# A change to a kernel

A Trainium2 kernel in Tile. Each change is traced through the code before it is run; then its result is given, and at the end why.

## The inputs

From the reference program:

~~~python
kernel_name = 'mk_perceiver_d1_seqx_r2_420c5b'
~~~

The reference program's inputs, by name, type and shape:

~~~text
x: float32 [8, 64, 512]
ctx_1024: float32 [8, 1601, 512]
L0_xattn_Wq: float32 [512, 512]
L0_xattn_Wk: float32 [512, 512]
L0_xattn_Wv: float32 [512, 512]
L0_xattn_gru_wih: float32 [1536, 512]
L0_xattn_gru_whh: float32 [1536, 512]
L0_xattn_gru_bih: float32 [1536]
L0_xattn_gru_bhh: float32 [1536]
L0_xattn_slot_norm_w: float32 [512]
L0_xattn_input_norm_w: float32 [512]
L0_attn_Wqkv: float32 [1536, 512]
L0_attn_bqkv: float32 [1536]
L0_attn_Wo: float32 [512, 512]
L0_attn_bo: float32 [512]
L0_ffn_router_w: float32 [512, 8]
L0_ffn_router_b: float32 [8]
L0_ffn_routed_w1: float32 [8, 512, 256]
L0_ffn_routed_w3: float32 [8, 512, 256]
L0_ffn_routed_w2: float32 [8, 256, 512]
L0_ffn_shared_w1: float32 [2, 512, 256]
L0_ffn_shared_w3: float32 [2, 512, 256]
L0_ffn_shared_w2: float32 [2, 256, 512]
~~~

## The kernel

This version passes the check below.

~~~python
from contextlib import ExitStack
import concourse.bass as bass
import concourse.tile as tile
from concourse import mybir
from concourse.bass import ts
from concourse.masks import make_identity
from concourse._compat import with_exitstack
F32 = mybir.dt.float32
I32 = mybir.dt.int32
AF = mybir.ActivationFunctionType
ALU = mybir.AluOpType
AX = mybir.AxisListType
P = 128
D = 512
DC = D // P
B, S = 8, 64
NPAIR = B * S // P
M = 1601
MT = 12
TAIL = M - MT * P
NMT = MT + 1
ITERS = 3
HEADS, HD = 16, 32
E, E_SH, HF = 8, 2, 256
RSQRT_SEED = 0x5F3759DF
@with_exitstack
def perceiver_kernel(
    ctx: ExitStack,
    tc: tile.TileContext,
    x, ctxp, wq, wk, wv, wihT, whhT, bih, bhh, snw, inw,
    wqkvT, bqkv, woT, bo,
    rw, rb, w1, w3, w2, sw1, sw3, sw2,
    out,
):
    nc = tc.nc
    const = ctx.enter_context(tc.tile_pool(name="const", bufs=1))
    big = ctx.enter_context(tc.tile_pool(name="big", bufs=19))
    tails = ctx.enter_context(tc.tile_pool(name="tails", bufs=2))
    small = ctx.enter_context(tc.tile_pool(name="small", bufs=3))
    ps = ctx.enter_context(tc.tile_pool(name="ps", bufs=8, space=bass.MemoryType.PSUM))
    phase = ctx.enter_context(ExitStack())
    def phase_pool(name):
        phase.close()
        return phase.enter_context(tc.tile_pool(name=name, bufs=1, reuse_waits="tile"))
    def chunk(name):
        return big.tile([P, 2048], F32, tag="chunk", name=name)
    def chunk3(name, a=DC):
        return chunk(name).rearrange("p (a f) -> p a f", a=a)
    def bank(name):
        return ps.tile([P, 512], F32, tag="bank", name=name)
    copies = [0]
    def evacuate(dst, src):
        copies[0] += 1
        if copies[0] % 2:
            nc.vector.tensor_copy(dst, src)
        else:
            nc.scalar.copy(dst, src)
    def rsqrt(dst, v, n, name):
        nc.vector.tensor_scalar(
            dst.bitcast(I32), v.bitcast(I32), 1, None, ALU.logical_shift_right
        )
        nc.vector.tensor_scalar(
            dst.bitcast(I32), dst.bitcast(I32), -1.0, float(RSQRT_SEED), ALU.mult, ALU.add
        )
        t = small.tile([P, 16], F32, tag="newton", name=f"newton_{name}")[:, :n]
        for _ in range(4):
            nc.vector.tensor_mul(t, dst, dst)
            nc.vector.scalar_tensor_tensor(t, t, -0.5, v, ALU.mult, ALU.mult)
            nc.vector.scalar_tensor_tensor(dst, t, 1.5, dst, ALU.add, ALU.mult)
    ident = const.tile([P, P], F32, name="ident")
    make_identity(nc, ident)
    ones = const.tile([P, 1], F32, name="ones")
    nc.gpsimd.memset(ones, 1.0)
    def transpose4(src, name, rows=P):
        pt = bank(f"tr_{name}").rearrange("p (c m) -> p c m", c=DC)
        for c in range(DC):
            nc.tensor.transpose(pt[:, c, :rows], src[:rows, ts(c, P)], ident[:rows, :rows])
        return pt[:, :, :rows]
    xall = const.tile([P, NPAIR, D], F32, name="xall")
    nc.sync.dma_start(xall, x.rearrange("(t p) d -> p t d", p=P))
    def load_w(src, j, name, eng=None):
        t = chunk3(name)
        (eng or nc.scalar).dma_start(
            t, src[:, ts(j, 512)].rearrange("(c p) f -> p c f", p=P)
        )
        return t
    wq_s, wk_s, wv_s = (load_w(w, 0, n) for w, n in ((wq, "wq"), (wk, "wk"), (wv, "wv")))
    snw_s = const.tile([P, DC], F32, name="snw_s")
    inw_s = const.tile([P, DC], F32, name="inw_s")
    with nc.allow_non_contiguous_dma(reason="two short vectors onto partitions"):
        nc.gpsimd.dma_start(snw_s, snw.rearrange("(c p) -> p c", p=P))
        nc.gpsimd.dma_start(inw_s, inw.rearrange("(c p) -> p c", p=P))
    qscale = const.tile([P, DC], F32, name="qscale")
    nc.vector.tensor_scalar_mul(qscale, inw_s, float(D) ** -0.5)
    b_i = const.tile([P, 3 * D], F32, name="b_i")
    b_hn = const.tile([P, D], F32, name="b_hn")
    nc.gpsimd.dma_start(b_i, bih.partition_broadcast(P))
    nc.gpsimd.dma_start(b_hn, bhh[2 * D :].partition_broadcast(P))
    b_h = chunk("b_h")[:, : 2 * D]
    nc.gpsimd.dma_start(b_h, bhh[: 2 * D].partition_broadcast(P))
    nc.vector.tensor_add(b_i[:, : 2 * D], b_i[:, : 2 * D], b_h)
    def matmul4(dst, lhsT, rhs, start=True, stop=True):
        for c in range(DC):
            nc.tensor.matmul(
                dst, lhsT=lhsT(c), rhs=rhs(c),
                start=start and c == 0, stop=stop and c == DC - 1,
            )
    wqk = chunk3("wqk")
    for dc in range(DC):
        pw = bank(f"pwqk_{dc}")
        matmul4(pw, lambda c: wq_s[:, c, ts(dc, P)], lambda c: wk_s[:, c, :])
        nc.vector.tensor_scalar_mul(wqk[:, dc, :], pw, snw_s[:, dc : dc + 1])
    wvi = []
    for j in range(3):
        wih_s = load_w(wihT, j, f"wih_{j}")
        t = chunk3(f"wvi_{j}")
        for dc in range(DC):
            pw = bank(f"pwvi_{j}_{dc}")
            matmul4(pw, lambda c: wv_s[:, c, ts(dc, P)], lambda c: wih_s[:, c, :])
            nc.vector.tensor_scalar_mul(t[:, dc, :], pw, inw_s[:, dc : dc + 1])
        wvi.append(t)
    whh_s = [load_w(whhT, j, f"whh_{j}") for j in range(3)]
    def layernorm(src, name, n=1):
        mv = small.tile([P, NPAIR, 2], F32, tag="mv", name=f"mv_{name}")
        for i in range(n):
            st = small.tile([P, 6], F32, tag="bnst", name=f"bnst_{name}_{i}")
            nc.vector.bn_stats(st, src[:, i, :])
            nc.vector.bn_aggr(mv[:, i, :], st)
        v = small.tile([P, NPAIR], F32, tag="lnv", name=f"lnv_{name}")[:, :n]
        r = small.tile([P, NPAIR], F32, tag="lnr", name=f"lnr_{name}")[:, :n]
        nc.vector.tensor_scalar_add(v, mv[:, :n, 1], 1e-5)
        rsqrt(r, v, n, f"ln_{name}")
        return mv, r
    def normalised(dst, src, mv, r, i):
        nc.vector.tensor_scalar(
            dst, src, mv[:, i, 0:1], r[:, i : i + 1], ALU.subtract, ALU.mult
        )
    mv0, r0 = layernorm(xall, "in", NPAIR)
    work = phase_pool("slot_work")
    for t in range(NPAIR):
        pn, pnT = [], []
        for j in range(2):
            b = 2 * t + j
            rows = ctxp[b, : MT * P, :].rearrange("(p i) d -> p i d", i=MT)
            nat = []
            for k in range(3):
                c = chunk3(f"pn_{b}_{k}")
                nc.sync.dma_start(c, rows[:, 4 * k : 4 * k + 4, :])
                nat += [c[:, i, :] for i in range(4)]
            tl = tails.tile([P, D], F32, tag="tail", name=f"pn_{b}_tail")
            nc.gpsimd.memset(tl, 0.0)
            nc.sync.dma_start(tl[:TAIL, :], ctxp[b, MT * P :, :])
            nat.append(tl)
            ss = small.tile([P, NMT], F32, tag="pss", name=f"pss_{b}", bufs=2)
            for i in range(NMT):
                junk = work.tile([P, D], F32, tag="junk", name=f"junk_{b}_{i}")
                nc.scalar.activation(junk, nat[i], AF.Square, accum_out=ss[:, i : i + 1])
            nc.vector.tensor_scalar(ss, ss, 1.0 / D, 1e-6, ALU.mult, ALU.add)
            ri = small.tile([P, NMT], F32, tag="pri", name=f"pri_{b}", bufs=2)
            rsqrt(ri, ss, NMT, f"p_{b}")
            trT = [chunk3(f"pnT_{b}_{k}") for k in range(3)]
            trT.append(
                tails.tile([P, DC, P], F32, tag="tailT", name=f"pnT_{b}_tail")
            )
            tr = []
            for i in range(NMT):
                nc.vector.tensor_scalar_mul(nat[i], nat[i], ri[:, i : i + 1])
                dst = trT[i // 4][:, :, ts(i % 4, P)]
                evacuate(dst, transpose4(nat[i], f"p_{b}_{i}"))
                tr.append(dst)
            pn.append(nat)
            pnT.append(tr)
        slots = work.tile([P, D], F32, tag="slots", name=f"slots_{t}_0", bufs=2)
        normalised(slots, xall[:, t, :], mv0, r0, t)
        for it in range(ITERS):
            n = f"{t}_{it}"
            ss = small.tile([P, 1], F32, tag="sss", name=f"sss_{n}")
            junk = work.tile([P, D], F32, tag="junk", name=f"junk_{n}")
            nc.scalar.activation(junk, slots, AF.Square, accum_out=ss)
            nc.vector.tensor_scalar(ss, ss, 1.0 / D, 1e-6, ALU.mult, ALU.add)
            ri = small.tile([P, 1], F32, tag="sri", name=f"sri_{n}")
            rsqrt(ri, ss, 1, f"s_{n}")
            sn = work.tile([P, D], F32, tag="nat", name=f"sn_{n}", bufs=2)
            nc.vector.tensor_scalar_mul(sn, slots, ri)
            sT = work.tile([P, DC, P], F32, tag="sT", name=f"sT_{n}")
            nc.scalar.copy(sT, transpose4(slots, f"s_{n}"))
            snT = work.tile([P, DC, P], F32, tag="aT", name=f"snT_{n}", bufs=2)
            nc.vector.tensor_copy(snT, transpose4(sn, f"sn_{n}"))
            pq = bank(f"pq_{n}").rearrange("p (c m) -> p c m", c=DC)
            for dc in range(DC):
                matmul4(
                    pq[:, dc, :], lambda c: wqk[:, c, ts(dc, P)], lambda c: snT[:, c, :]
                )
            qT = work.tile([P, DC, P], F32, tag="qT", name=f"qT_{n}")
            nc.vector.tensor_mul(qT, pq, qscale.unsqueeze(2).to_broadcast([P, DC, P]))
            att = []
            for j in range(2):
                e = work.tile([P, NMT, S], F32, tag="wide", name=f"e_{n}_{j}", bufs=2)
                halves = ((0, 8), (8, NMT))
                scs = []
                for lo, hi in halves:
                    sc = bank(f"sc_{n}_{j}_{lo}").rearrange("p (i k) -> p i k", k=S)
                    for i in range(lo, hi):
                        matmul4(
                            sc[:, i - lo, :],
                            lambda c: pnT[j][i][:, c, :],
                            lambda c: qT[:, c, ts(j, S)],
                        )
                    scs.append(sc)
                mx = small.tile([P, NMT], F32, tag="mx", name=f"mx_{n}_{j}")
                for (lo, hi), sc in zip(halves, scs):
                    nc.vector.reduce_max(mx[:, lo:hi], sc[:, : hi - lo, :], axis=AX.X)
                    nc.vector.tensor_sub(
                        e[:, lo:hi, :], sc[:, : hi - lo, :],
                        mx[:, lo:hi].unsqueeze(2).to_broadcast([P, hi - lo, S]),
                    )
                    nc.scalar.activation(e[:, lo:hi, :], e[:, lo:hi, :], AF.Exp)
                sm = small.tile([P, NMT], F32, tag="sm", name=f"sm_{n}_{j}")
                nc.vector.reduce_sum(sm, e, axis=AX.X)
                nc.vector.reciprocal(sm, sm)
                nc.vector.tensor_mul(e, e, sm.unsqueeze(2).to_broadcast([P, NMT, S]))
                att.append(e)
            pr, pz, phn = (bank(f"{g}_{n}") for g in ("pr", "pz", "phn"))
            for j, pg in enumerate((pr, pz, phn)):
                matmul4(
                    pg, lambda c: sT[:, c, :], lambda c: whh_s[j][:, c, :], stop=j == 2
                )
            pu = bank(f"pu_{n}")
            pc = bank(f"pc_{n}")
            for i in range(NMT):
                k = P if i < MT else TAIL
                for j in range(2):
                    h = slice(j * S, (j + 1) * S)
                    nc.tensor.matmul(
                        pu[h, :], lhsT=att[j][:k, i, :], rhs=pn[j][i][:k, :],
                        start=i == 0, stop=i == MT,
                    )
                    nc.tensor.matmul(
                        pc[h, 0:1], lhsT=att[j][:k, i, :], rhs=ones[:k, :],
                        start=i == 0, stop=i == MT,
                    )
            cs = small.tile([P, 1], F32, tag="cs", name=f"cs_{n}")
            nc.vector.tensor_scalar_add(cs, pc[:, 0:1], 1e-6)
            nc.vector.reciprocal(cs, cs)
            upd = work.tile([P, D], F32, tag="nat", name=f"upd_{n}", bufs=2)
            nc.vector.tensor_scalar_mul(upd, pu, cs)
            uT = work.tile([P, DC, P], F32, tag="aT", name=f"uT_{n}", bufs=2)
            nc.vector.tensor_copy(uT, transpose4(upd, f"u_{n}"))
            pxn = bank(f"pxn_{n}")
            for j, pg in enumerate((pr, pz, pxn)):
                matmul4(
                    pg, lambda c: uT[:, c, :], lambda c: wvi[j][:, c, :], start=j == 2
                )
            rz = work.tile([P, 2, D], F32, tag="wide", name=f"rz_{n}", bufs=2)
            nn = work.tile([P, 2, D], F32, tag="wide", name=f"nn_{n}", bufs=2)
            u, v = nn[:, 0, :], nn[:, 1, :]
            nc.vector.tensor_add(u, phn, b_hn)
            nc.vector.tensor_add(rz[:, 0, :], pr, b_i[:, :D])
            nc.scalar.activation(rz[:, 0, :], rz[:, 0, :], AF.Tanh, scale=0.5)
            nc.vector.tensor_add(rz[:, 1, :], pz, b_i[:, D : 2 * D])
            nc.scalar.activation(rz[:, 1, :], rz[:, 1, :], AF.Tanh, scale=0.5)
            nc.vector.tensor_add(v, pxn, b_i[:, 2 * D :])
            nc.vector.scalar_tensor_tensor(u, rz[:, 0, :], 1.0, u, ALU.add, ALU.mult)
            nc.vector.scalar_tensor_tensor(v, u, 0.5, v, ALU.mult, ALU.add)
            nc.scalar.activation(v, v, AF.Tanh)
            nc.vector.tensor_sub(u, slots, v)
            nc.vector.scalar_tensor_tensor(u, rz[:, 1, :], 1.0, u, ALU.add, ALU.mult)
            slots = work.tile([P, D], F32, tag="slots", name=f"slots_{t}_{it + 1}", bufs=2)
            nc.vector.scalar_tensor_tensor(slots, u, 0.5, v, ALU.mult, ALU.add)
        nc.vector.tensor_add(xall[:, t, :], xall[:, t, :], slots)
    wqkv_s = [load_w(wqkvT, j, f"wqkv_{j}", nc.sync) for j in range(3)]
    wo_s = load_w(woT, 0, "wo", nc.sync)
    bqkv_b = chunk("bqkv_b")
    nc.sync.dma_start(bqkv_b[:, : 3 * D], bqkv.partition_broadcast(P))
    bo_b = bqkv_b[:, 3 * D :]
    nc.sync.dma_start(bo_b, bo.partition_broadcast(P))
    rw_s = const.tile([P, DC, E], F32, name="rw_s")
    nc.sync.dma_start(rw_s, rw.rearrange("(c p) e -> p c e", p=P))
    rb_b = const.tile([P, E], F32, name="rb_b")
    nc.sync.dma_start(rb_b, rb.partition_broadcast(P))
    work = phase_pool("attn_work")
    NI = 8
    A = 4
    scale = float(HD) ** -0.5
    mv1, r1 = layernorm(xall, "att", NPAIR)
    for tp in range(NPAIR // 2):
        psc = [
            bank(f"psc_{tp}_{q}").rearrange("p (i t) -> p i t", t=64) for q in range(4)
        ]
        vn = []
        for h in range(2):
            t = 2 * tp + h
            hx = work.tile([P, D], F32, tag="nat", name=f"ha_{t}")
            normalised(hx, xall[:, t, :], mv1, r1, t)
            hT = work.tile([P, DC, P], F32, tag="aT", name=f"haT_{t}")
            evacuate(hT, transpose4(hx, f"ha_{t}"))
            heads = chunk(f"heads_{t}")
            tr = []
            for j in range(3):
                pp = bank(f"pqkv_{t}_{j}")
                matmul4(pp, lambda c: hT[:, c, :], lambda c: wqkv_s[j][:, c, :])
                nat = work.tile([P, D], F32, tag="junk", name=f"qkv_{t}_{j}", bufs=2)
                nc.vector.tensor_add(nat, pp, bqkv_b[:, ts(j, D)])
                blk = work.tile([P, D], F32, tag="blk", name=f"qkvT_{t}_{j}", bufs=2)
                nc.vector.transpose(blk, nat)
                re = heads[:, ts(j, D)].rearrange("p (i g a) -> p i g a", i=NI, a=A)
                nc.gpsimd.tensor_copy(
                    re.rearrange("p i g a -> p g i a"),
                    blk.rearrange("p (g i a) -> p g i a", g=HEADS, a=A),
                )
                tr.append(re.rearrange("p i g a -> p i (g a)"))
            qT, kT, vT = tr
            for i in range(NI):
                for q in range(4):
                    r = slice(q * 32, (q + 1) * 32)
                    nc.tensor.matmul(
                        psc[q][h * 64 : h * 64 + 64, i, :],
                        lhsT=qT[r, i, :], rhs=kT[r, i, :], start=True, stop=True,
                    )
            pv = bank(f"pv_{t}").rearrange("p (i c) -> p i c", i=4)
            for ip in range(4):
                nc.tensor.transpose(
                    pv[:, ip, :],
                    vT[:, 2 * ip : 2 * ip + 2, :].rearrange("p i s -> p (i s)"),
                    ident,
                )
            v = work.tile([P, 4, P], F32, tag="vn", name=f"vn_{t}", bufs=2)
            evacuate(v, pv)
            vn.append(v)
        po = [
            bank(f"po_{tp}_{par}").rearrange("p (h s) -> p h s", h=2) for par in range(2)
        ]
        for q in range(4):
            mx = small.tile([P, NI], F32, tag="amx", name=f"amx_{tp}_{q}")
            nc.vector.reduce_max(mx, psc[q], axis=AX.X)
            e = work.tile([P, NI, 64], F32, tag="ae", name=f"ae_{tp}_{q}", bufs=2)
            nc.vector.tensor_sub(e, psc[q], mx.unsqueeze(2).to_broadcast([P, NI, 64]))
            nc.scalar.activation(e, e, AF.Exp, scale=scale)
            sm = small.tile([P, NI], F32, tag="asm", name=f"asm_{tp}_{q}")
            nc.vector.reduce_sum(sm, e, axis=AX.X)
            nc.vector.reciprocal(sm, sm)
            nc.vector.tensor_mul(e, e, sm.unsqueeze(2).to_broadcast([P, NI, 64]))
            pt = bank(f"pat_{tp}_{q}").rearrange("p (i s) -> p i s", i=4)
            for ip in range(4):
                nc.tensor.transpose(
                    pt[:, ip, :],
                    e[:, 2 * ip : 2 * ip + 2, :].rearrange("p i s -> p (i s)"),
                    ident,
                )
            eT = work.tile([P, 4, P], F32, tag="aeT", name=f"aeT_{tp}_{q}", bufs=2)
            evacuate(eT, pt)
            for ip in range(4):
                for h in range(2):
                    for par in range(2):
                        r = slice(par * 64, par * 64 + 64)
                        nc.tensor.matmul(
                            po[par][q * 32 : q * 32 + 32, h, ts(ip, 64)],
                            lhsT=vn[h][r, ip, ts(q, 32)],
                            rhs=eT[r, ip, ts(h, 64)],
                            start=True, stop=True,
                        )
        for h in range(2):
            t = 2 * tp + h
            oT = work.tile([P, HEADS, 4, 2, A], F32, tag="junk", name=f"oT_{t}", bufs=2)
            for par in range(2):
                nc.vector.tensor_copy(
                    oT[:, :, :, par, :].rearrange("p g i a -> p i g a"),
                    po[par][:, h, :].rearrange("p (i g a) -> p i g a", i=4, a=A),
                )
            on = work.tile([P, D], F32, tag="nat", name=f"on_{t}")
            nc.vector.transpose(on, oT.rearrange("p g i r a -> p (g i r a)"))
            onT = work.tile([P, DC, P], F32, tag="aT", name=f"onT_{t}")
            evacuate(onT, transpose4(on, f"on_{t}"))
            pp = bank(f"pwo_{t}")
            matmul4(pp, lambda c: onT[:, c, :], lambda c: wo_s[:, c, :])
            nc.gpsimd.tensor_add(xall[:, t, :], xall[:, t, :], bo_b)
            nc.vector.tensor_add(xall[:, t, :], pp, xall[:, t, :])
    work = phase_pool("ffn_work")
    NT = NPAIR * P
    hT = chunk3("hT")
    lg = small.tile([P, NPAIR, E], F32, tag="lg", name="lg", bufs=1)
    mv2, r2 = layernorm(xall, "ffn", NPAIR)
    for t in range(NPAIR):
        hx = work.tile([P, D], F32, tag="nat", name=f"hf_{t}")
        normalised(hx, xall[:, t, :], mv2, r2, t)
        evacuate(hT[:, :, ts(t, P)], transpose4(hx, f"hf_{t}"))
        pl = bank(f"pl_{t}")
        matmul4(pl[:, :E], lambda c: hT[:, c, ts(t, P)], lambda c: rw_s[:, c, :])
        nc.vector.tensor_add(lg[:, t, :], pl[:, :E], rb_b)
    def e_tile(name):
        return small.tile([P, NPAIR, E], F32, tag=name, name=name, bufs=1)
    def row(name):
        return small.tile([P, NPAIR], F32, tag=name, name=name, bufs=1)
    def wide(v):
        return v.unsqueeze(2).to_broadcast([P, NPAIR, E])
    rank = e_tile("rank")
    for e in range(E):
        nc.gpsimd.memset(rank[:, :, e : e + 1], float(E - e))
    hot, top = [], []
    left = lg
    for i in range(2):
        m = row(f"top{i}")
        nc.vector.reduce_max(m, left, axis=AX.X)
        o = e_tile(f"hot{i}")
        nc.vector.tensor_tensor(o, left, wide(m), ALU.is_equal)
        nc.vector.tensor_mul(o, o, rank)
        first = row(f"first{i}")
        nc.vector.reduce_max(first, o, axis=AX.X)
        nc.vector.tensor_tensor(o, o, wide(first), ALU.is_equal)
        hot.append(o)
        top.append(m)
        if i == 0:
            left = e_tile("left")
            nc.vector.scalar_tensor_tensor(left, o, -3.0e38, lg, ALU.mult, ALU.add)
    g1, g2 = row("g1"), row("g2")
    nc.vector.tensor_sub(g2, top[1], top[0])
    nc.scalar.activation(g2, g2, AF.Exp)
    nc.vector.tensor_scalar_add(g1, g2, 1.0)
    nc.vector.reciprocal(g1, g1)
    nc.vector.tensor_mul(g2, g2, g1)
    gates = e_tile("gates")
    nc.vector.tensor_mul(gates, hot[0], wide(g1))
    nc.vector.tensor_mul(hot[1], hot[1], wide(g2))
    nc.vector.tensor_add(gates, gates, hot[1])
    HC = HF // P
    experts = [(sw1, sw3, sw2, [0, 1], None)]
    experts += [(w1, w3, w2, [e], e) for e in range(E)]
    for wa, wb, wc, which, gate in experts:
        hidden = []
        for e in which:
            n = f"{'s' if gate is None else 'r'}{e}"
            up = chunk(f"up_{n}").rearrange("p (w c f) -> p w c f", w=2, c=DC)
            nc.sync.dma_start(up[:, 0], wa[e].rearrange("(c p) f -> p c f", p=P))
            nc.sync.dma_start(up[:, 1], wb[e].rearrange("(c p) f -> p c f", p=P))
            dn = chunk(f"dn_{n}")
            down = dn[:, :1024].rearrange("p (c f) -> p c f", c=HC)
            g = dn[:, 1024:].rearrange("p (c f) -> p c f", c=HC)
            nc.sync.dma_start(down, wc[e].rearrange("(c p) f -> p c f", p=P))
            for hc in range(HC):
                pa, pb = bank(f"pa_{n}_{hc}"), bank(f"pb_{n}_{hc}")
                matmul4(pa, lambda c: up[:, 0, c, ts(hc, P)], lambda c: hT[:, c, :])
                matmul4(pb, lambda c: up[:, 1, c, ts(hc, P)], lambda c: hT[:, c, :])
                th = work.tile([P, NT], F32, tag="ae", name=f"th_{n}_{hc}", bufs=2)
                nc.scalar.activation(th, pa, AF.Tanh, scale=0.5)
                nc.vector.scalar_tensor_tensor(th, th, 1.0, pa, ALU.add, ALU.mult)
                nc.vector.scalar_tensor_tensor(
                    g[:, hc, :], th, 0.5, pb, ALU.mult, ALU.mult
                )
                hidden.append((g[:, hc, :], down[:, hc, :]))
        for t in range(NPAIR):
            py = bank(f"py_{n}_{t}")
            for i, (g, down) in enumerate(hidden):
                nc.tensor.matmul(
                    py, lhsT=g[:, ts(t, P)], rhs=down,
                    start=i == 0, stop=i == len(hidden) - 1,
                )
            if gate is None:
                nc.vector.tensor_add(xall[:, t, :], py, xall[:, t, :])
            else:
                nc.vector.scalar_tensor_tensor(
                    xall[:, t, :], py, gates[:, t, gate : gate + 1], xall[:, t, :],
                    ALU.mult, ALU.add,
                )
            if gate == E - 1:
                nc.scalar.dma_start(out[ts(t, P), :], xall[:, t, :])
def kernel(**inputs):
    import numpy as np
    import concourse.bacc as bacc
    from concourse.bass_utils import run_bass_kernel_spmd as run
    given = {k: np.asarray(v) for k, v in inputs.items()}
    xa = {k[len("L0_xattn_"):]: v for k, v in given.items() if k.startswith("L0_xattn_")}
    at = {k[len("L0_attn_"):]: v for k, v in given.items() if k.startswith("L0_attn_")}
    ff = {k[len("L0_ffn_"):]: v for k, v in given.items() if k.startswith("L0_ffn_")}
    def by_kind(w):
        return np.moveaxis(w.reshape(HEADS, 3, HD, -1), 1, 0).reshape(w.shape)
    arrays = {
        "x": given["x"].reshape(B * S, D),
        "ctxp": given["ctx_1024"],
        "wq": xa["Wq"], "wk": xa["Wk"], "wv": xa["Wv"],
        "wihT": xa["gru_wih"].T, "whhT": xa["gru_whh"].T,
        "bih": xa["gru_bih"], "bhh": xa["gru_bhh"],
        "snw": xa["slot_norm_w"], "inw": xa["input_norm_w"],
        "wqkvT": by_kind(at["Wqkv"]).T, "bqkv": by_kind(at["bqkv"]),
        "woT": at["Wo"].T, "bo": at["bo"],
        "rw": ff["router_w"], "rb": ff["router_b"],
        "w1": ff["routed_w1"], "w3": ff["routed_w3"], "w2": ff["routed_w2"],
        "sw1": ff["shared_w1"], "sw3": ff["shared_w3"], "sw2": ff["shared_w2"],
    }
    arrays = {k: np.ascontiguousarray(v) for k, v in arrays.items()}
    nc = bacc.Bacc("TRN2", target_bir_lowering=False, num_devices=1)
    args = [
        nc.dram_tensor(f"in_{k}", v.shape, mybir.dt.from_np(v.dtype), kind="ExternalInput").ap()
        for k, v in arrays.items()
    ]
    out = nc.dram_tensor("out", (B * S, D), F32, kind="ExternalOutput").ap()
    with tile.TileContext(nc) as tc:
        perceiver_kernel(tc, *args, out)
    r = run(nc, [{f"in_{k}": v for k, v in arrays.items()}], core_ids=[0])
    return np.asarray(r.results[0]["out"]).reshape(B, S, D)
~~~

## The check

Each version is built for the chip and then run in the instruction-level simulator with its race detector on. The run must end, and the outputs must be finite and agree with the reference within bounds. A version can fail by a data race, a semaphore race, a deadlock, NaN or inf, wrong values, a read of memory that it has not written, or a refusal by the build. The simulator fills memory that was never written with NaN and refuses most reads of bytes that still belong to an earlier tile. Tile gives a tile its slot at its first write; tiles of one tag take their slots in the order in which the code first writes them, while other ready work may be reordered; a deadlock over slots is found when the kernel is built.

## Change 1, to the kernel above

~~~diff
--- before.py
+++ after.py
@@ -23,6 +23,9 @@
 HEADS, HD = 16, 32
 E, E_SH, HF = 8, 2, 256
 RSQRT_SEED = 0x5F3759DF
+GROUPS = ((0, 384), (384, 768), (768, 1152), (1152, M))
+GW = max(hi - lo for lo, hi in GROUPS)
+NATW = D + 1
 @with_exitstack
 def perceiver_kernel(
     ctx: ExitStack,
@@ -34,20 +37,24 @@
 ):
     nc = tc.nc
     const = ctx.enter_context(tc.tile_pool(name="const", bufs=1))
-    big = ctx.enter_context(tc.tile_pool(name="big", bufs=19))
-    tails = ctx.enter_context(tc.tile_pool(name="tails", bufs=2))
+    big = ctx.enter_context(tc.tile_pool(name="big", bufs=1))
     small = ctx.enter_context(tc.tile_pool(name="small", bufs=3))
-    ps = ctx.enter_context(tc.tile_pool(name="ps", bufs=8, space=bass.MemoryType.PSUM))
+    ps = ctx.enter_context(tc.tile_pool(name="ps", bufs=4, space=bass.MemoryType.PSUM))
+    dram = ctx.enter_context(
+        tc.tile_pool(name="dram", bufs=1, space=bass.MemoryType.DRAM)
+    )
     phase = ctx.enter_context(ExitStack())
     def phase_pool(name):
         phase.close()
         return phase.enter_context(tc.tile_pool(name=name, bufs=1, reuse_waits="tile"))
-    def chunk(name):
-        return big.tile([P, 2048], F32, tag="chunk", name=name)
-    def chunk3(name, a=DC):
-        return chunk(name).rearrange("p (a f) -> p a f", a=a)
-    def bank(name):
-        return ps.tile([P, 512], F32, tag="bank", name=name)
+    SLOTS = {"w": (7, 2048), "nat": (5, 4 * NATW), "ctxT": (5, DC * GW)}
+    def chunk(name, tag="w"):
+        bufs, width = SLOTS[tag]
+        return big.tile([P, width], F32, tag=tag, name=name, bufs=bufs)
+    def chunk3(name, tag="w", a=DC):
+        return chunk(name, tag)[:, :2048].rearrange("p (a f) -> p a f", a=a)
+    def bank(name, tag="ring"):
+        return ps.tile([P, 512], F32, tag=tag, name=name)
     copies = [0]
     def evacuate(dst, src):
         copies[0] += 1
@@ -62,29 +69,32 @@
         nc.vector.tensor_scalar(
             dst.bitcast(I32), dst.bitcast(I32), -1.0, float(RSQRT_SEED), ALU.mult, ALU.add
         )
-        t = small.tile([P, 16], F32, tag="newton", name=f"newton_{name}")[:, :n]
+        t = small.tile([P, 2 * NMT], F32, tag="newton", name=f"newton_{name}")[:, :n]
         for _ in range(4):
             nc.vector.tensor_mul(t, dst, dst)
             nc.vector.scalar_tensor_tensor(t, t, -0.5, v, ALU.mult, ALU.mult)
             nc.vector.scalar_tensor_tensor(dst, t, 1.5, dst, ALU.add, ALU.mult)
     ident = const.tile([P, P], F32, name="ident")
     make_identity(nc, ident)
-    ones = const.tile([P, 1], F32, name="ones")
-    nc.gpsimd.memset(ones, 1.0)
-    def transpose4(src, name, rows=P):
-        pt = bank(f"tr_{name}").rearrange("p (c m) -> p c m", c=DC)
+    def transpose4(src, name, rows=P, tag="ring"):
+        pt = bank(f"tr_{name}", tag).rearrange("p (c m) -> p c m", c=DC)
         for c in range(DC):
             nc.tensor.transpose(pt[:, c, :rows], src[:rows, ts(c, P)], ident[:rows, :rows])
         return pt[:, :, :rows]
     xall = const.tile([P, NPAIR, D], F32, name="xall")
-    nc.sync.dma_start(xall, x.rearrange("(t p) d -> p t d", p=P))
-    def load_w(src, j, name, eng=None):
-        t = chunk3(name)
-        (eng or nc.scalar).dma_start(
-            t, src[:, ts(j, 512)].rearrange("(c p) f -> p c f", p=P)
-        )
+    def queue(dst, src):
+        tc.keep_in_program_order(nc.sync.dma_start(dst, src))
+    def load_w(src, j, name, eng=None, dst=None):
+        t = chunk3(name) if dst is None else dst
+        issue = eng if eng is queue else eng.dma_start
+        issue(t, src[:, ts(j, 512)].rearrange("(c p) f -> p c f", p=P))
         return t
-    wq_s, wk_s, wv_s = (load_w(w, 0, n) for w, n in ((wq, "wq"), (wk, "wk"), (wv, "wv")))
+    setup = phase_pool("setup")
+    def temp_w(name):
+        return setup.tile([P, DC, D], F32, tag=name, name=name)
+    wq_s = load_w(wq, 0, "wq", nc.scalar, chunk3("wq", "nat"))
+    wk_s = load_w(wk, 0, "wk", nc.sync, chunk3("wk", "nat"))
+    wv_s = load_w(wv, 0, "wv", nc.scalar, temp_w("wv"))
     snw_s = const.tile([P, DC], F32, name="snw_s")
     inw_s = const.tile([P, DC], F32, name="inw_s")
     with nc.allow_non_contiguous_dma(reason="two short vectors onto partitions"):
@@ -92,13 +102,6 @@
         nc.gpsimd.dma_start(inw_s, inw.rearrange("(c p) -> p c", p=P))
     qscale = const.tile([P, DC], F32, name="qscale")
     nc.vector.tensor_scalar_mul(qscale, inw_s, float(D) ** -0.5)
-    b_i = const.tile([P, 3 * D], F32, name="b_i")
-    b_hn = const.tile([P, D], F32, name="b_hn")
-    nc.gpsimd.dma_start(b_i, bih.partition_broadcast(P))
-    nc.gpsimd.dma_start(b_hn, bhh[2 * D :].partition_broadcast(P))
-    b_h = chunk("b_h")[:, : 2 * D]
-    nc.gpsimd.dma_start(b_h, bhh[: 2 * D].partition_broadcast(P))
-    nc.vector.tensor_add(b_i[:, : 2 * D], b_i[:, : 2 * D], b_h)
     def matmul4(dst, lhsT, rhs, start=True, stop=True):
         for c in range(DC):
             nc.tensor.matmul(
@@ -107,19 +110,19 @@
             )
     wqk = chunk3("wqk")
     for dc in range(DC):
-        pw = bank(f"pwqk_{dc}")
+        pw = bank(f"pwqk_{dc}", ("ring", "gate")[dc % 2])
         matmul4(pw, lambda c: wq_s[:, c, ts(dc, P)], lambda c: wk_s[:, c, :])
         nc.vector.tensor_scalar_mul(wqk[:, dc, :], pw, snw_s[:, dc : dc + 1])
     wvi = []
     for j in range(3):
-        wih_s = load_w(wihT, j, f"wih_{j}")
+        wih_s = load_w(wihT, j, f"wih_{j}", (nc.sync, nc.scalar)[j % 2], temp_w(f"wih_{j}"))
         t = chunk3(f"wvi_{j}")
         for dc in range(DC):
-            pw = bank(f"pwvi_{j}_{dc}")
+            pw = bank(f"pwvi_{j}_{dc}", ("ring", "gate")[dc % 2])
             matmul4(pw, lambda c: wv_s[:, c, ts(dc, P)], lambda c: wih_s[:, c, :])
             nc.vector.tensor_scalar_mul(t[:, dc, :], pw, inw_s[:, dc : dc + 1])
         wvi.append(t)
-    whh_s = [load_w(whhT, j, f"whh_{j}") for j in range(3)]
+    nc.sync.dma_start(xall, x.rearrange("(t p) d -> p t d", p=P))
     def layernorm(src, name, n=1):
         mv = small.tile([P, NPAIR, 2], F32, tag="mv", name=f"mv_{name}")
         for i in range(n):
@@ -136,148 +139,238 @@
             dst, src, mv[:, i, 0:1], r[:, i : i + 1], ALU.subtract, ALU.mult
         )
     mv0, r0 = layernorm(xall, "in", NPAIR)
-    work = phase_pool("slot_work")
-    for t in range(NPAIR):
-        pn, pnT = [], []
+    kept = [
+        [
+            dram.tile([P, DC * (hi - lo)], F32, name=f"kept_{b}_{g}")
+            for g, (lo, hi) in enumerate(GROUPS)
+        ]
+        for b in range(B)
+    ]
+    rms_of, inv_of = {}, {}
+    def load_rows(t, name):
+        rows = []
+        for j in range(2):
+            rows.append([])
+        for k in range(3):
+            for j in range(2):
+                b = 2 * t + j
+                c = chunk(f"pn_{b}_{k}_{name}", "nat").rearrange("p (a f) -> p a f", a=4)
+                src = ctxp[b, : MT * P, :].rearrange("(p i) d -> p i d", i=MT)
+                queue(c[:, :, :D], src[:, 4 * k : 4 * k + 4, :])
+                rows[j] += [(c, i) for i in range(4)]
         for j in range(2):
             b = 2 * t + j
-            rows = ctxp[b, : MT * P, :].rearrange("(p i) d -> p i d", i=MT)
-            nat = []
+            tl = big.tile([P, 1, NATW], F32, tag="tail", name=f"tail_{b}_{name}", bufs=2)
+            queue(tl[:TAIL, 0, :D], ctxp[b, MT * P :, :])
+            rows[j].append((tl, 0))
+        return rows
+    def set_rms(t, rows):
+        for j in range(2):
             for k in range(3):
-                c = chunk3(f"pn_{b}_{k}")
-                nc.sync.dma_start(c, rows[:, 4 * k : 4 * k + 4, :])
-                nat += [c[:, i, :] for i in range(4)]
-            tl = tails.tile([P, D], F32, tag="tail", name=f"pn_{b}_tail")
-            nc.gpsimd.memset(tl, 0.0)
-            nc.sync.dma_start(tl[:TAIL, :], ctxp[b, MT * P :, :])
-            nat.append(tl)
-            ss = small.tile([P, NMT], F32, tag="pss", name=f"pss_{b}", bufs=2)
-            for i in range(NMT):
-                junk = work.tile([P, D], F32, tag="junk", name=f"junk_{b}_{i}")
-                nc.scalar.activation(junk, nat[i], AF.Square, accum_out=ss[:, i : i + 1])
-            nc.vector.tensor_scalar(ss, ss, 1.0 / D, 1e-6, ALU.mult, ALU.add)
-            ri = small.tile([P, NMT], F32, tag="pri", name=f"pri_{b}", bufs=2)
-            rsqrt(ri, ss, NMT, f"p_{b}")
-            trT = [chunk3(f"pnT_{b}_{k}") for k in range(3)]
-            trT.append(
-                tails.tile([P, DC, P], F32, tag="tailT", name=f"pnT_{b}_tail")
+                nc.gpsimd.tensor_copy(
+                    rows[j][4 * k][0][:, :, D], rms_of[t][:, 4 * k : 4 * k + 4, j]
+                )
+            nc.gpsimd.tensor_copy(
+                rows[j][MT][0][:TAIL, :, D], rms_of[t][:TAIL, MT : MT + 1, j]
             )
-            tr = []
-            for i in range(NMT):
-                nc.vector.tensor_scalar_mul(nat[i], nat[i], ri[:, i : i + 1])
-                dst = trT[i // 4][:, :, ts(i % 4, P)]
-                evacuate(dst, transpose4(nat[i], f"p_{b}_{i}"))
-                tr.append(dst)
-            pn.append(nat)
-            pnT.append(tr)
-        slots = work.tile([P, D], F32, tag="slots", name=f"slots_{t}_0", bufs=2)
-        normalised(slots, xall[:, t, :], mv0, r0, t)
-        for it in range(ITERS):
-            n = f"{t}_{it}"
-            ss = small.tile([P, 1], F32, tag="sss", name=f"sss_{n}")
-            junk = work.tile([P, D], F32, tag="junk", name=f"junk_{n}")
-            nc.scalar.activation(junk, slots, AF.Square, accum_out=ss)
-            nc.vector.tensor_scalar(ss, ss, 1.0 / D, 1e-6, ALU.mult, ALU.add)
-            ri = small.tile([P, 1], F32, tag="sri", name=f"sri_{n}")
-            rsqrt(ri, ss, 1, f"s_{n}")
-            sn = work.tile([P, D], F32, tag="nat", name=f"sn_{n}", bufs=2)
-            nc.vector.tensor_scalar_mul(sn, slots, ri)
-            sT = work.tile([P, DC, P], F32, tag="sT", name=f"sT_{n}")
-            nc.scalar.copy(sT, transpose4(slots, f"s_{n}"))
-            snT = work.tile([P, DC, P], F32, tag="aT", name=f"snT_{n}", bufs=2)
-            nc.vector.tensor_copy(snT, transpose4(sn, f"sn_{n}"))
-            pq = bank(f"pq_{n}").rearrange("p (c m) -> p c m", c=DC)
-            for dc in range(DC):
-                matmul4(
-                    pq[:, dc, :], lambda c: wqk[:, c, ts(dc, P)], lambda c: snT[:, c, :]
-                )
-            qT = work.tile([P, DC, P], F32, tag="qT", name=f"qT_{n}")
-            nc.vector.tensor_mul(qT, pq, qscale.unsqueeze(2).to_broadcast([P, DC, P]))
-            att = []
+    def prepare(t):
+        rows = load_rows(t, "a")
+        ss = small.tile([P, NMT, 2], F32, tag="pss", name=f"pss_{t}", bufs=4)
+        nc.gpsimd.memset(ss, 0.0)
+        cols = []
+        for j in range(2):
+            cols.append([None] * len(GROUPS))
+        for g, (lo, hi) in enumerate(GROUPS):
             for j in range(2):
-                e = work.tile([P, NMT, S], F32, tag="wide", name=f"e_{n}_{j}", bufs=2)
-                halves = ((0, 8), (8, NMT))
-                scs = []
-                for lo, hi in halves:
-                    sc = bank(f"sc_{n}_{j}_{lo}").rearrange("p (i k) -> p i k", k=S)
-                    for i in range(lo, hi):
-                        matmul4(
-                            sc[:, i - lo, :],
-                            lambda c: pnT[j][i][:, c, :],
-                            lambda c: qT[:, c, ts(j, S)],
-                        )
-                    scs.append(sc)
-                mx = small.tile([P, NMT], F32, tag="mx", name=f"mx_{n}_{j}")
-                for (lo, hi), sc in zip(halves, scs):
-                    nc.vector.reduce_max(mx[:, lo:hi], sc[:, : hi - lo, :], axis=AX.X)
-                    nc.vector.tensor_sub(
-                        e[:, lo:hi, :], sc[:, : hi - lo, :],
-                        mx[:, lo:hi].unsqueeze(2).to_broadcast([P, hi - lo, S]),
+                b = 2 * t + j
+                ct = chunk(f"pT_{b}_{g}_a", "ctxT")[:, : DC * (hi - lo)]
+                c3 = ct.rearrange("p (c m) -> p c m", c=DC)
+                for i in range(lo // P, (hi + P - 1) // P):
+                    k = P if i < MT else TAIL
+                    src = rows[j][i][0][:k, rows[j][i][1], :D]
+                    junk = work.tile([P, D], F32, tag="junk", name=f"junk_{b}_{i}")
+                    nc.scalar.activation(
+                        junk[:k], src, AF.Square, accum_out=ss[:k, i, j : j + 1]
                     )
-                    nc.scalar.activation(e[:, lo:hi, :], e[:, lo:hi, :], AF.Exp)
-                sm = small.tile([P, NMT], F32, tag="sm", name=f"sm_{n}_{j}")
-                nc.vector.reduce_sum(sm, e, axis=AX.X)
-                nc.vector.reciprocal(sm, sm)
-                nc.vector.tensor_mul(e, e, sm.unsqueeze(2).to_broadcast([P, NMT, S]))
-                att.append(e)
-            pr, pz, phn = (bank(f"{g}_{n}") for g in ("pr", "pz", "phn"))
-            for j, pg in enumerate((pr, pz, phn)):
-                matmul4(
-                    pg, lambda c: sT[:, c, :], lambda c: whh_s[j][:, c, :], stop=j == 2
-                )
-            pu = bank(f"pu_{n}")
-            pc = bank(f"pc_{n}")
-            for i in range(NMT):
-                k = P if i < MT else TAIL
+                    evacuate(
+                        c3[:, :, i * P - lo : i * P - lo + k],
+                        transpose4(src, f"p_{b}_{i}", k, "gate"),
+                    )
+                nc.gpsimd.dma_start(kept[b][g], ct)
+                cols[j][g] = c3
+        v = small.tile([P, NMT, 2], F32, tag="pv", name=f"pv_{t}", bufs=2)
+        nc.vector.tensor_scalar(v, ss, 1.0 / D, 1e-6, ALU.mult, ALU.add)
+        ri = const.tile([P, NMT, 2], F32, name=f"inv_{t}")
+        flat = "p i j -> p (i j)"
+        rsqrt(ri.rearrange(flat), v.rearrange(flat), 2 * NMT, f"p_{t}")
+        rms = const.tile([P, NMT, 2], F32, name=f"rms_{t}")
+        nc.vector.tensor_mul(rms, v, ri)
+        inv_of[t], rms_of[t] = ri, rms
+        return cols
+    def load_columns(t, name):
+        cols = [[], []]
+        for g, (lo, hi) in enumerate(GROUPS):
+            for j in range(2):
+                ct = chunk(f"pT_{2 * t + j}_{g}_{name}", "ctxT")[:, : DC * (hi - lo)]
+                queue(ct, kept[2 * t + j][g])
+                cols[j].append(ct.rearrange("p (c m) -> p c m", c=DC))
+        return cols
+    whh_s = [load_w(whhT, j, f"whh_{j}", nc.scalar) for j in range(3)]
+    b_i = const.tile([P, 3 * D], F32, name="b_i")
+    b_hn = const.tile([P, D], F32, name="b_hn")
+    nc.gpsimd.dma_start(b_i, bih.partition_broadcast(P))
+    nc.gpsimd.dma_start(b_hn, bhh[2 * D :].partition_broadcast(P))
+    b_h = setup.tile([P, 2 * D], F32, tag="b_h", name="b_h")
+    nc.gpsimd.dma_start(b_h, bhh[: 2 * D].partition_broadcast(P))
+    nc.vector.tensor_add(b_i[:, : 2 * D], b_i[:, : 2 * D], b_h)
+    work = phase_pool("slot_work")
+    slots_of, sT_of = {}, {}
+    def attend(t, it, cols):
+        n = f"{t}_{it}"
+        slots = slots_of[t]
+        sT = work.tile([P, DC, P], F32, tag="sT", name=f"sT_{n}", bufs=2)
+        nc.vector.tensor_copy(sT, transpose4(slots, f"s_{n}"))
+        sT_of[t] = sT
+        ss = small.tile([P, 1], F32, tag="sss", name=f"sss_{n}")
+        junk = work.tile([P, D], F32, tag="junk", name=f"junk_{n}")
+        nc.scalar.activation(junk, slots, AF.Square, accum_out=ss)
+        nc.vector.tensor_scalar(ss, ss, 1.0 / D, 1e-6, ALU.mult, ALU.add)
+        ri = small.tile([P, 1], F32, tag="sri", name=f"sri_{n}")
+        pq = bank(f"pq_{n}")
+        matmul4(pq, lambda c: sT[:, c, :], lambda c: wqk[:, c, :])
+        q = work.tile([P, D], F32, tag="nat", name=f"q_{n}", bufs=2)
+        nc.scalar.copy(q, pq)
+        rsqrt(ri, ss, 1, f"s_{n}")
+        qT = work.tile([P, DC, P], F32, tag="qT", name=f"qT_{n}")
+        nc.vector.tensor_mul(
+            qT, transpose4(q, f"q_{n}"), qscale.unsqueeze(2).to_broadcast([P, DC, P])
+        )
+        raw = work.tile([P, NMT * P], F32, tag="wide", name=f"raw_{n}", bufs=3)
+        nc.gpsimd.memset(raw[:, M:], 0.0)
+        for g, (lo, hi) in enumerate(GROUPS):
+            sc = bank(f"sc_{n}_{g}")[:, : hi - lo]
+            for c in range(DC):
                 for j in range(2):
-                    h = slice(j * S, (j + 1) * S)
                     nc.tensor.matmul(
-                        pu[h, :], lhsT=att[j][:k, i, :], rhs=pn[j][i][:k, :],
+                        sc[j * S : (j + 1) * S, :],
+                        lhsT=qT[:, c, ts(j, S)], rhs=cols[j][g][:, c, :],
+                        start=c == 0, stop=c == DC - 1,
+                    )
+            nc.scalar.mul(raw[:, lo:hi], sc, ri)
+        e = work.tile([P, NMT * P], F32, tag="wide", name=f"e_{n}", bufs=3)
+        mx = small.tile([P, 2 * NMT], F32, tag="mx", name=f"mx_{n}")
+        sm = small.tile([P, 2 * NMT], F32, tag="sm", name=f"sm_{n}")
+        inv = inv_of[t].rearrange("p i j -> p (i j)")
+        for lo in range(0, NMT, 4):
+            hi = min(lo + 4, NMT)
+            pt = bank(f"tr_e_{n}_{lo}")[:, : (hi - lo) * P]
+            for i in range(lo, hi):
+                nc.tensor.transpose(pt[:, ts(i - lo, P)], raw[:, ts(i, P)], ident)
+            r, w = slice(2 * lo, 2 * hi), 2 * (hi - lo)
+            def rows3(v):
+                return v.rearrange("p (r k) -> p r k", k=S)
+            def wide(v):
+                return v[:, r].unsqueeze(2).to_broadcast([P, w, S])
+            ee = rows3(e[:, lo * P : hi * P])
+            nc.vector.reduce_max(mx[:, r], rows3(pt), axis=AX.X)
+            nc.vector.tensor_sub(ee, rows3(pt), wide(mx))
+            nc.vector.tensor_mul(ee, ee, wide(inv))
+            nc.scalar.activation(ee, ee, AF.Exp)
+            nc.vector.reduce_sum(sm[:, r], ee, axis=AX.X)
+            nc.vector.reciprocal(sm[:, r], sm[:, r])
+            nc.vector.tensor_mul(sm[:, r], sm[:, r], inv[:, r])
+            nc.vector.tensor_mul(ee, ee, wide(sm))
+        return e.rearrange("p (i k) -> p i k", k=P)
+    def recur(t, it):
+        n = f"{t}_{it}"
+        banks = [bank(f"{g}_{n}", "gate") for g in ("pr", "pz", "phn", "pxn")]
+        for j, pg in enumerate(banks[:3]):
+            matmul4(
+                pg, lambda c: sT_of[t][:, c, :], lambda c: whh_s[j][:, c, :], stop=j == 2
+            )
+        return banks
+    def update(t, it, e, rows, banks=None):
+        n = f"{t}_{it}"
+        slots = slots_of[t]
+        set_rms(t, rows)
+        H = D // 2
+        pa, pb = bank(f"pu_{n}_a"), bank(f"pu_{n}_b")
+        for i in range(NMT):
+            k = P if i < MT else TAIL
+            for dst, cs in ((pa[:, :H], slice(0, H)), (pb[:, : H + 1], slice(H, NATW))):
+                for j in range(2):
+                    c, a = rows[j][i]
+                    nc.tensor.matmul(
+                        dst[j * S : (j + 1) * S, :],
+                        lhsT=e[:k, i, ts(j, S)], rhs=c[:k, a, cs],
                         start=i == 0, stop=i == MT,
                     )
-                    nc.tensor.matmul(
-                        pc[h, 0:1], lhsT=att[j][:k, i, :], rhs=ones[:k, :],
-                        start=i == 0, stop=i == MT,
-                    )
-            cs = small.tile([P, 1], F32, tag="cs", name=f"cs_{n}")
-            nc.vector.tensor_scalar_add(cs, pc[:, 0:1], 1e-6)
-            nc.vector.reciprocal(cs, cs)
-            upd = work.tile([P, D], F32, tag="nat", name=f"upd_{n}", bufs=2)
-            nc.vector.tensor_scalar_mul(upd, pu, cs)
-            uT = work.tile([P, DC, P], F32, tag="aT", name=f"uT_{n}", bufs=2)
-            nc.vector.tensor_copy(uT, transpose4(upd, f"u_{n}"))
-            pxn = bank(f"pxn_{n}")
-            for j, pg in enumerate((pr, pz, pxn)):
-                matmul4(
-                    pg, lambda c: uT[:, c, :], lambda c: wvi[j][:, c, :], start=j == 2
-                )
-            rz = work.tile([P, 2, D], F32, tag="wide", name=f"rz_{n}", bufs=2)
-            nn = work.tile([P, 2, D], F32, tag="wide", name=f"nn_{n}", bufs=2)
-            u, v = nn[:, 0, :], nn[:, 1, :]
-            nc.vector.tensor_add(u, phn, b_hn)
-            nc.vector.tensor_add(rz[:, 0, :], pr, b_i[:, :D])
-            nc.scalar.activation(rz[:, 0, :], rz[:, 0, :], AF.Tanh, scale=0.5)
-            nc.vector.tensor_add(rz[:, 1, :], pz, b_i[:, D : 2 * D])
-            nc.scalar.activation(rz[:, 1, :], rz[:, 1, :], AF.Tanh, scale=0.5)
-            nc.vector.tensor_add(v, pxn, b_i[:, 2 * D :])
-            nc.vector.scalar_tensor_tensor(u, rz[:, 0, :], 1.0, u, ALU.add, ALU.mult)
-            nc.vector.scalar_tensor_tensor(v, u, 0.5, v, ALU.mult, ALU.add)
-            nc.scalar.activation(v, v, AF.Tanh)
-            nc.vector.tensor_sub(u, slots, v)
-            nc.vector.scalar_tensor_tensor(u, rz[:, 1, :], 1.0, u, ALU.add, ALU.mult)
-            slots = work.tile([P, D], F32, tag="slots", name=f"slots_{t}_{it + 1}", bufs=2)
-            nc.vector.scalar_tensor_tensor(slots, u, 0.5, v, ALU.mult, ALU.add)
-        nc.vector.tensor_add(xall[:, t, :], xall[:, t, :], slots)
-    wqkv_s = [load_w(wqkvT, j, f"wqkv_{j}", nc.sync) for j in range(3)]
-    wo_s = load_w(woT, 0, "wo", nc.sync)
+        pr, pz, phn, pxn = banks or recur(t, it)
+        cs = small.tile([P, 1], F32, tag="cs", name=f"cs_{n}")
+        nc.vector.tensor_scalar_add(cs, pb[:, H : H + 1], 1e-6)
+        nc.vector.reciprocal(cs, cs)
+        upd = work.tile([P, D], F32, tag="nat", name=f"upd_{n}", bufs=2)
+        nc.vector.tensor_scalar_mul(upd[:, :H], pa[:, :H], cs)
+        nc.scalar.mul(upd[:, H:], pb[:, :H], cs)
+        uT = work.tile([P, DC, P], F32, tag="uT", name=f"uT_{n}")
+        nc.vector.tensor_copy(uT, transpose4(upd, f"u_{n}"))
+        for j, pg in enumerate((pr, pz, pxn)):
+            matmul4(
+                pg, lambda c: uT[:, c, :], lambda c: wvi[j][:, c, :], start=j == 2
+            )
+        r, z, u, v = (
+            work.tile([P, D], F32, tag=f"gate_{g}", name=f"{g}_{n}") for g in "rzuv"
+        )
+        nc.vector.tensor_add(u, phn, b_hn)
+        nc.vector.tensor_add(r, pr, b_i[:, :D])
+        nc.scalar.activation(r, r, AF.Tanh, scale=0.5)
+        nc.vector.tensor_add(z, pz, b_i[:, D : 2 * D])
+        nc.scalar.activation(z, z, AF.Tanh, scale=0.5)
+        nc.vector.tensor_add(v, pxn, b_i[:, 2 * D :])
+        nc.vector.scalar_tensor_tensor(u, r, 1.0, u, ALU.add, ALU.mult)
+        nc.vector.scalar_tensor_tensor(v, u, 0.5, v, ALU.mult, ALU.add)
+        nc.scalar.activation(v, v, AF.Tanh)
+        nc.vector.tensor_sub(u, slots, v)
+        nc.vector.scalar_tensor_tensor(u, z, 1.0, u, ALU.add, ALU.mult)
+        new = work.tile([P, D], F32, tag="slots", name=f"slots_{t}_{it + 1}", bufs=4)
+        nc.vector.scalar_tensor_tensor(new, u, 0.5, v, ALU.mult, ALU.add)
+        slots_of[t] = new
+        if it == ITERS - 1:
+            nc.gpsimd.tensor_add(xall[:, t, :], xall[:, t, :], new)
+    def first_half(t, it):
+        if it == 0:
+            slots_of[t] = work.tile([P, D], F32, tag="slots", name=f"slots_{t}_0", bufs=4)
+            normalised(slots_of[t], xall[:, t, :], mv0, r0, t)
+            cols = prepare(t)
+        else:
+            cols = load_columns(t, str(it))
+        return attend(t, it, cols)
+    def second_half(t, it, att, banks=None):
+        update(t, it, att, load_rows(t, str(it)), banks)
+    lead = [(t, it) for t in (0, 2) for it in range(ITERS)]
+    trail = [(t, it) for t in (1, 3) for it in range(ITERS)]
+    att = first_half(*lead[0])
+    second_half(*lead[0], att, recur(*lead[0]))
+    for n, unit in enumerate(trail):
+        att = first_half(*unit)
+        ahead = lead[n + 1] if n + 1 < len(lead) else None
+        if ahead:
+            att_ahead = first_half(*ahead)
+        second_half(*unit, att)
+        if ahead:
+            second_half(*ahead, att_ahead)
+    wqkv_s = [
+        load_w(wqkvT, j, f"wqkv_{j}", queue, chunk3(f"wqkv_{j}", "nat")) for j in range(3)
+    ]
+    wo_s = load_w(woT, 0, "wo", queue, chunk3("wo", "nat"))
     bqkv_b = chunk("bqkv_b")
-    nc.sync.dma_start(bqkv_b[:, : 3 * D], bqkv.partition_broadcast(P))
+    queue(bqkv_b[:, : 3 * D], bqkv.partition_broadcast(P))
     bo_b = bqkv_b[:, 3 * D :]
-    nc.sync.dma_start(bo_b, bo.partition_broadcast(P))
+    queue(bo_b, bo.partition_broadcast(P))
     rw_s = const.tile([P, DC, E], F32, name="rw_s")
-    nc.sync.dma_start(rw_s, rw.rearrange("(c p) e -> p c e", p=P))
+    queue(rw_s, rw.rearrange("(c p) e -> p c e", p=P))
     rb_b = const.tile([P, E], F32, name="rb_b")
-    nc.sync.dma_start(rb_b, rb.partition_broadcast(P))
+    queue(rb_b, rb.partition_broadcast(P))
     work = phase_pool("attn_work")
     NI = 8
     A = 4
@@ -285,7 +378,7 @@
     mv1, r1 = layernorm(xall, "att", NPAIR)
     for tp in range(NPAIR // 2):
         psc = [
-            bank(f"psc_{tp}_{q}").rearrange("p (i t) -> p i t", t=64) for q in range(4)
+            bank(f"psc_{tp}_{q}", "gate").rearrange("p (i t) -> p i t", t=64) for q in range(4)
         ]
         vn = []
         for h in range(2):
@@ -429,15 +522,17 @@
         hidden = []
         for e in which:
             n = f"{'s' if gate is None else 'r'}{e}"
-            up = chunk(f"up_{n}").rearrange("p (w c f) -> p w c f", w=2, c=DC)
-            nc.sync.dma_start(up[:, 0], wa[e].rearrange("(c p) f -> p c f", p=P))
-            nc.sync.dma_start(up[:, 1], wb[e].rearrange("(c p) f -> p c f", p=P))
+            up = chunk(f"up_{n}", "nat")[:, :2048].rearrange(
+                "p (w c f) -> p w c f", w=2, c=DC
+            )
+            queue(up[:, 0], wa[e].rearrange("(c p) f -> p c f", p=P))
+            queue(up[:, 1], wb[e].rearrange("(c p) f -> p c f", p=P))
             dn = chunk(f"dn_{n}")
             down = dn[:, :1024].rearrange("p (c f) -> p c f", c=HC)
             g = dn[:, 1024:].rearrange("p (c f) -> p c f", c=HC)
-            nc.sync.dma_start(down, wc[e].rearrange("(c p) f -> p c f", p=P))
+            queue(down, wc[e].rearrange("(c p) f -> p c f", p=P))
             for hc in range(HC):
-                pa, pb = bank(f"pa_{n}_{hc}"), bank(f"pb_{n}_{hc}")
+                pa, pb = bank(f"pa_{n}_{hc}"), bank(f"pb_{n}_{hc}", "gate")
                 matmul4(pa, lambda c: up[:, 0, c, ts(hc, P)], lambda c: hT[:, c, :])
                 matmul4(pb, lambda c: up[:, 1, c, ts(hc, P)], lambda c: hT[:, c, :])
                 th = work.tile([P, NT], F32, tag="ae", name=f"th_{n}_{hc}", bufs=2)
@@ -448,7 +543,7 @@
                 )
                 hidden.append((g[:, hc, :], down[:, hc, :]))
         for t in range(NPAIR):
-            py = bank(f"py_{n}_{t}")
+            py = bank(f"py_{n}_{t}", ("ring", "gate")[t % 2])
             for i, (g, down) in enumerate(hidden):
                 nc.tensor.matmul(
                     py, lhsT=g[:, ts(t, P)], rhs=down,
~~~

### Trace

1. Hunks in order.
   - Constants: `GROUPS` cuts the 1601 columns at 384, 768 and 1152, giving widths 384, 384, 384, 449. `GW` is 449 and `NATW` is 513.
   - Pools: `big` gets tags w (7), nat (5), ctxT (5), tail (2). `ps` gets tags ring and gate, 4 each. A DRAM pool is added and `ones` is dropped.
   - Setup: `wv`, `wih_j` and `b_h` move to a `setup` pool; `wq` and `wk` borrow nat slots. `queue` keeps sync DMAs in program order.
   - Slot phase: rewritten as `prepare`, `load_columns`, `attend`, `recur` and `update`, with a lead/trail schedule.
   - Tail: attention and FFN tiles get new tags and `queue`.

2. PSUM and SBUF space. Two tags of 4 banks make 8, all there are. SBUF bytes per partition, each tile rounded up to 32:
   - const: 512 + 8192 + 96 + 6144 + 2048 + 8×128 + 128 + 32 = 18176.
   - big: 7×8192 = 57344; 5×8224 = 41120; 5×7200 = 36000; 2×2080 = 4160; together 138624.
   - small: newton 384; mv, bnst, lnv, lnr 384; pss 512; pv 256; sss, sri 192; mx, sm 768; cs 96; amx, asm 192; lg and five expert tiles 768; six rows 192; together 3744.
   - slot_work: slots 8192, sT 4096, junk 2048, nat 4096, qT 2048, wide 3×6656 = 19968, uT 2048, gates 8192; together 50688.

   The total is 211232 against about 208 KiB, so about 1,600 bytes remain. `setup` needs 36864 and shares that region with slot_work. It fits, narrowly.

3. Can six nat tiles in five slots deadlock in `update`? The sync queue is k0j0, k0j1, k1j0, k1j1, k2j0, k2j1, tail0, tail1. The sixth load waits for k0j0, which is released after the matmuls i=0..3. Those run `cs = slice(H, NATW)` for j=0 and j=1, so they need `set_rms` on k0j0 and k0j1. In text, the copy to tail0 stands before the copy to k0j1, and tail0 is queued behind the sixth load. Only the sync DMAs are kept in order. The k0j1 copy is ready once its load is placed, and ready work may be reordered. Then i=0..3 run, k0j0 frees, and k2j1 and the tails follow. No cycle remains.

4. Same question in `prepare`. Group 0 uses i=0..2 and group 1 uses i=3..5, so k0j0 is finished with in g1j0, the third ctxT tile. The sixth nat and both tails then load. ctxT tile six (g2j1) must wait for g0j0, whose readers are the `kept` store and `attend`'s first score matmuls. What do those need? `slots`, `sT`, `pq`, `q` and `qT`, all through ring banks, whereas prepare's transposes hold gate banks. The tag junk is shared, and attend's junk follows all 26 of prepare's. Those squares read nat and tail rows, never ctxT, so they finish. The tag newton is alike: `rsqrt` for p needs only `ss`. The score matmuls therefore proceed and release ctxT.

5. Gate banks. `recur(*lead[0])` writes pr, pz, phn; pxn is first written in `update`, before `prepare(1)`'s gate tiles in text. Trip n=2 places prepare(2) ahead of recur(1,2); prepare(2) drains through attend(2,0), which uses ring only, and `pu` for (1,2) comes later on ring. The last trip (3,2) has no `ahead`.

6. Held tiles at a middle trip. wide: raw(1,1), e(1,1), raw(0,2), then e(0,2) takes raw(1,1)'s slot; three suffice. sT: two live, two slots. slots: at most two old and two new, four slots. work nat: q, q, upd, upd, each freed in turn. Tag w holds wqk, three wvi and three whh, exactly 7; `bqkv_b` waits for the slot phase to release one.

7. Unwritten bytes. Tails are no longer zeroed; every read is limited to `[:k]` or `[:TAIL]`, with TAIL = 65. `pss` is memset, so its unused rows give v = 1e-6 and inv about 1000, finite. `raw[:, M:]` is zeroed over 1601..1663 before the i=12 transpose. Column D is written by `set_rms` from `rms[:, 4k:4k+4, j]`, shape [128, 4] on both sides. All of `ct` is filled: group 3 gets 128×3+65 = 449 columns per chunk before `nc.gpsimd.dma_start(kept[b][g], ct)`.

8. Values. The scores are slots on partitions and columns i·128+p; `rows[j][i]` holds context row 12p+i (for i = 12, row 1536+p), so the transposed `e` matches. `ri` scales raw by slot partition, the row factor `inv` multiplies after the max is subtracted, and inv > 0, so the softmax is unchanged. `sm` carries 1/sum times inv, which normalises the context rows. Column D gives e·inv·rms = e, since rms·inv = v·inv² = 1, so the denominator equals the old `pc`. `pq` now yields slots by features and is transposed, the same product as before.

9. PSUM rules. In sc, pa and pb, j=0 writes quadrants 0–1 and j=1 quadrants 2–3. The Trainium skill's PSUM page says the start flag clears bits per bank and written quadrant, so the two groups do not erase each other. All use row tile 0. `pb` is read by VectorE for `cs`, then by ScalarE with `cs` as scale, hence ordered. GpSimd touches only SBUF: among others rms copies, memsets, xall.

10. DRAM traffic. `kept` is a pool tile, written through gpsimd and read by `queue(ct, kept…)`. The DMA page says a queue does not order a dependent pair; the tracked tile supplies the semaphore wait. The eight inv/rms tiles in const carry distinct names and no tag; if names did not separate them, inv_1 would wait on inv_0. The `kept` tiles are named the same way inside a comprehension, so the name must serve as the tag. The printed lines do not settle that.

11. Attention and FFN. psc takes all four gate banks; pt, po0, po1, tr and pwo use ring, with po holding two, leaving two. nat holds wqkv×3 and wo, one slot plus released ones for `up`. pa is on ring, pb on gate, py alternates.

12. Weighing: no certain fault was found. The riskiest access is the column D write behind a blocked sixth nat load; the line that closes it is `tc.keep_in_program_order(nc.sync.dma_start(dst, src))`, which fixes only the sync order and leaves GpSimd free. Residual risks are a slot deadlock first, then space. The forecast is that the version should pass.

Verdict before the run: it passes the check (chance of passing: 77 in 100).

### Result

The version passed the check. It also gave the right result on a Trainium2 chip.

## Why change 1 passed

A near version deadlocked:

~~~text
DeadlockException: Deadlock detected!
Tile pss_3_2882 (needed by I-2883, InstMemset from kernel.py::179) is waiting for a slot of tag 'pss' of pool 'small' (bufs=2); all of that tag's slots are held by pss_1_694, pss_2_2485.
Tile pn_2_0_a_678 (needed by I-679, InstDMACopy from kernel.py::86) is waiting for a slot of tag 'nat' of pool 'big' (bufs=6); all of that tag's slots are held by pn_0_0_a_281, pn_0_1_a_285, pn_0_2_a_289, pn_1_0_a_283, pn_1_1_a_287, pn_1_2_a_291.
If the tiles on a line above must be live at the same time, raise bufs= for their tag or give some of them another tag.
  line 582, in kernel: with tile.TileContext(nc) as tc:
~~~

From that version to this one (the hunks that bear on the fault; 3 others are left out):

~~~diff
--- before.py
+++ after.py
@@ -48,5 +48,5 @@
         phase.close()
         return phase.enter_context(tc.tile_pool(name=name, bufs=1, reuse_waits="tile"))
-    SLOTS = {"w": (7, 2048), "nat": (6, 4 * NATW), "ctxT": (4, DC * GW)}
+    SLOTS = {"w": (7, 2048), "nat": (5, 4 * NATW), "ctxT": (5, DC * GW)}
     def chunk(name, tag="w"):
         bufs, width = SLOTS[tag]
@@ -176,5 +176,5 @@
     def prepare(t):
         rows = load_rows(t, "a")
-        ss = small.tile([P, NMT, 2], F32, tag="pss", name=f"pss_{t}", bufs=2)
+        ss = small.tile([P, NMT, 2], F32, tag="pss", name=f"pss_{t}", bufs=4)
         nc.gpsimd.memset(ss, 0.0)
         cols = []
@@ -207,5 +207,5 @@
         nc.vector.tensor_mul(rms, v, ri)
         inv_of[t], rms_of[t] = ri, rms
-        return rows, cols
+        return cols
     def load_columns(t, name):
         cols = [[], []]
@@ -334,21 +338,26 @@
         if it == ITERS - 1:
             nc.gpsimd.tensor_add(xall[:, t, :], xall[:, t, :], new)
-    for pair in range(0, NPAIR, 2):
-        both = (pair, pair + 1)
-        for t in both:
+    def first_half(t, it):
+        if it == 0:
             slots_of[t] = work.tile([P, D], F32, tag="slots", name=f"slots_{t}_0", bufs=4)
             normalised(slots_of[t], xall[:, t, :], mv0, r0, t)
-        for it in range(ITERS):
-            att, rows = {}, {}
-            for t in both:
-                if it == 0:
-                    rows[t], cols = prepare(t)
-                else:
-                    cols = load_columns(t, str(it))
-                att[t] = attend(t, it, cols)
-            for t in both:
-                if it:
-                    rows[t] = load_rows(t, str(it))
-                update(t, it, att[t], rows[t])
+            cols = prepare(t)
+        else:
+            cols = load_columns(t, str(it))
+        return attend(t, it, cols)
+    def second_half(t, it, att, banks=None):
+        update(t, it, att, load_rows(t, str(it)), banks)
+    lead = [(t, it) for t in (0, 2) for it in range(ITERS)]
+    trail = [(t, it) for t in (1, 3) for it in range(ITERS)]
+    att = first_half(*lead[0])
+    second_half(*lead[0], att, recur(*lead[0]))
+    for n, unit in enumerate(trail):
+        att = first_half(*unit)
+        ahead = lead[n + 1] if n + 1 < len(lead) else None
+        if ahead:
+            att_ahead = first_half(*ahead)
+        second_half(*unit, att)
+        if ahead:
+            second_half(*ahead, att_ahead)
     wqkv_s = [
         load_w(wqkvT, j, f"wqkv_{j}", queue, chunk3(f"wqkv_{j}", "nat")) for j in range(3)
~~~

The easiest place to break was how long `prepare`'s rows hold "nat" slots. In the near version `prepare` ended with `return rows, cols`, and `update(t, it, att[t], rows[t])` read those rows only after the loop had called `prepare` and `attend` for the second `t`. The message shows all 6 slots held by `pn_0_*` and `pn_1_*`, the rows of t=0, while `pn_2_0_a` (t=1) waits.

Those rows are freed by the `pu_0_0` matmuls. These write "ring" tiles that stand in the code after `attend(1, 0)`'s, whose scores need `pn_2`. The stated rule that tiles of one tag are first written in code order closes the cycle. The message names no ring tile, so that link is likely, read from the code. `pss_3` waiting on `pss_1` looks secondary: `pss_1` cannot finish without the rows of t=1.

Here `prepare` ends with `return cols`, so its rows end at its own squares and transposes. `second_half` reloads them with `load_rows(t, str(it))`, after every `first_half` of its trip; the first unit completes before `prepare(1)`. So 5 "nat" slots pass where 6 deadlocked. `bufs=4` for "pss" lets all four memsets have a slot; whether 2 would do here was not run.

The trace in hindsight. Steps 3 and 4 decided it, by following "nat" releases within one load. They did not state that `return cols` plus the reload ends the hold across `first_half` and `second_half`, so the reason is partial.

Step 9, "GpSimd touches only SBUF", holds for its compute instructions, the kind that step lists. Its queue also issues DMAs such as `nc.gpsimd.dma_start(kept[b][g], ct)`, which writes DRAM; none of them touches PSUM.

Step 12, "the line that closes it" is `tc.keep_in_program_order`: false. That line keeps the tails behind the sixth load.

The space total 211232 and the 26 squares recount correctly. Step 10 left tile names open; the build settles that this does not stop this version.

To carry over. When two units are interleaved, check whether tiles loaded for one stay held until a step that stands in the code after the other unit's loads, and whether that step's PSUM tag must first be written after tiles that need those loads.
